# Causal mask of the score passes: part moved into constant rows of the Q and K operands, with new loads and waits

A Trainium2 kernel in raw Bass, reviewed for correctness before it was run.

## The reference

~~~python
import numpy as np
import jax
import jax.numpy as jnp
def _softmax(x, axis=-1):
    return jax.nn.softmax(x, axis=axis)
def _gelu(x):
    return jax.nn.gelu(x, approximate=True)
def _silu(x):
    return jax.nn.silu(x)
def _sigmoid(x):
    return jax.nn.sigmoid(x)
def _layernorm(x, axis=-1, eps=1e-05):
    m = jnp.mean(x, axis=axis, keepdims=True)
    v = jnp.var(x, axis=axis, keepdims=True)
    return (x - m) / jnp.sqrt(v + eps)
def _scatter_add(tgt, idx, src, axis=0):
    return tgt.at[idx].add(src)
def _segment_sum(src, seg, n):
    return jax.ops.segment_sum(src, seg, n)
kernel_name = 'mk_macaron_d2_jaxref_r8_bb349e'
def setup_inputs(seed: int=0):
    np.random.seed(seed)
    _w = jnp.asarray
    def _L0_attn_setup():
        import jax, jax.numpy as jnp
        import numpy as np
        import math
        IN_DIM = 128
        LATENT_DIM = 32
        OUT_DIM = 128
        def _kaiming(key, fan_out, fan_in):
            std = math.sqrt(2.0 / fan_in)
            return jax.random.normal(key, (fan_out, fan_in), dtype=jnp.float32) * std
        key = jax.random.key(seed)
        kx, kt, kp, kg = jax.random.split(key, 4)
        x = jax.random.normal(kx, (8, 512, IN_DIM), dtype=jnp.float32)
        W_theta = _kaiming(kt, LATENT_DIM, IN_DIM)
        W_phi = _kaiming(kp, LATENT_DIM, IN_DIM)
        W_g = _kaiming(kg, OUT_DIM, IN_DIM)
        return {'x': x, 'W_theta': W_theta, 'W_phi': W_phi, 'W_g': W_g}
    _L0_attn_in = _L0_attn_setup()
    def _L0_ffn_setup():
        import jax, jax.numpy as jnp
        import numpy as np
        D_IN, D_HID = (128, 512)
        def _ternary(key, shape):
            return jax.random.randint(key, shape, -1, 2).astype(jnp.float32)
        def _tlin(x, w, s):
            return jnp.einsum('bsi,oi->bso', x, w) * s
        key = jax.random.key(seed)
        ks = jax.random.split(key, 12)
        inv = lambda fan: 1.0 / np.sqrt(fan).astype(np.float32)
        return {'x': jax.random.normal(ks[0], (4, 256, D_IN), dtype=jnp.float32), 'w1_w': _ternary(ks[1], (D_HID, D_IN)), 'w1_s': jax.random.uniform(ks[2], (D_HID,), dtype=jnp.float32) * inv(D_IN), 'w2_w': _ternary(ks[3], (D_HID, D_IN)), 'w2_s': jax.random.uniform(ks[4], (D_HID,), dtype=jnp.float32) * inv(D_IN), 'h1_w': _ternary(ks[5], (D_HID, D_HID)), 'h1_s': jax.random.uniform(ks[6], (D_HID,), dtype=jnp.float32) * inv(D_HID), 'h2_w': _ternary(ks[7], (D_HID, D_HID)), 'h2_s': jax.random.uniform(ks[8], (D_HID,), dtype=jnp.float32) * inv(D_HID), 'w3_w': _ternary(ks[9], (D_IN, D_HID)), 'w3_s': jax.random.uniform(ks[10], (D_IN,), dtype=jnp.float32) * inv(D_HID)}
    _L0_ffn_in = _L0_ffn_setup()
    def _L1_attn_setup():
        import jax, jax.numpy as jnp
        import numpy as np
        NUM_HEADS = 16
        THETA = 10000.0
        def _rope(x, theta):
            S, d_k = (x.shape[1], x.shape[-1])
            k = jnp.arange(d_k // 2, dtype=jnp.float32)
            inv_freq = theta ** (-2.0 * k / d_k)
            ang = jnp.arange(S, dtype=jnp.float32)[:, None] * inv_freq
            cos = jnp.cos(ang)[None, :, None, :]
            sin = jnp.sin(ang)[None, :, None, :]
            x_even = x[..., 0::2]
            x_odd = x[..., 1::2]
            y_even = cos * x_even - sin * x_odd
            y_odd = sin * x_even + cos * x_odd
            y = jnp.stack([y_even, y_odd], axis=-1)
            return y.reshape(x.shape)
        key = jax.random.key(seed)
        ks = jax.random.split(key, 5)
        B, S, D = (2, 256, 128)
        std = 1.0 / np.sqrt(D)
        return {'in_features': jax.random.normal(ks[0], (B, S, D), dtype=jnp.float32), 'W_Q': jax.random.normal(ks[1], (D, D), dtype=jnp.float32) * std, 'W_K': jax.random.normal(ks[2], (D, D), dtype=jnp.float32) * std, 'W_V': jax.random.normal(ks[3], (D, D), dtype=jnp.float32) * std, 'W_O': jax.random.normal(ks[4], (D, D), dtype=jnp.float32) * std}
    _L1_attn_in = _L1_attn_setup()
    def _L1_ffn_setup():
        import jax, jax.numpy as jnp
        import numpy as np
        B, L, H = (8, 256, 128)
        E, K, R = (8, 2, 64)
        def _gates(cls_tok, Wr):
            logits = cls_tok @ Wr.T
            top_vals, top_idx = jax.lax.top_k(logits, K)
            neg_inf = jnp.full_like(logits, -jnp.inf)
            rows = jnp.arange(logits.shape[0])[:, None]
            masked = neg_inf.at[rows, top_idx].set(top_vals)
            return jax.nn.softmax(masked, axis=-1)
        key = jax.random.key(seed)
        k1, k2, k3, k4 = jax.random.split(key, 4)
        x = jax.random.normal(k1, (B, L, H), dtype=jnp.float32)
        Wr = jax.random.normal(k2, (E, H), dtype=jnp.float32) * (1.0 / np.sqrt(H))
        A = jax.random.normal(k3, (E, R, H), dtype=jnp.float32) * (1.0 / np.sqrt(H))
        Bw = jax.random.normal(k4, (E, H, R), dtype=jnp.float32) * (1.0 / np.sqrt(R))
        return {'x': x, 'Wr': Wr, 'A': A, 'Bw': Bw}
    _L1_ffn_in = _L1_ffn_setup()
    _d = {'L0_attn_x': _L0_attn_in['x'], 'L0_attn_W_theta': _L0_attn_in['W_theta'], 'L0_attn_W_phi': _L0_attn_in['W_phi'], 'L0_attn_W_g': _L0_attn_in['W_g'], 'L0_ffn_w1_w': _L0_ffn_in['w1_w'], 'L0_ffn_w1_s': _L0_ffn_in['w1_s'], 'L0_ffn_w2_w': _L0_ffn_in['w2_w'], 'L0_ffn_w2_s': _L0_ffn_in['w2_s'], 'L0_ffn_h1_w': _L0_ffn_in['h1_w'], 'L0_ffn_h1_s': _L0_ffn_in['h1_s'], 'L0_ffn_h2_w': _L0_ffn_in['h2_w'], 'L0_ffn_h2_s': _L0_ffn_in['h2_s'], 'L0_ffn_w3_w': _L0_ffn_in['w3_w'], 'L0_ffn_w3_s': _L0_ffn_in['w3_s'], 'L1_attn_W_Q': _L1_attn_in['W_Q'], 'L1_attn_W_K': _L1_attn_in['W_K'], 'L1_attn_W_V': _L1_attn_in['W_V'], 'L1_attn_W_O': _L1_attn_in['W_O'], 'L1_ffn_Wr': _L1_ffn_in['Wr'], 'L1_ffn_A': _L1_ffn_in['A'], 'L1_ffn_Bw': _L1_ffn_in['Bw']}
    _x0 = _d['L0_attn_x']
    _d['L0_attn_x'] = jax.random.normal(jax.random.fold_in(jax.random.key(seed), 1), (16, 256, 128), dtype=_x0.dtype)
    del _x0
    return _d
def reference(L0_attn_x, L0_attn_W_theta, L0_attn_W_phi, L0_attn_W_g, L0_ffn_w1_w, L0_ffn_w1_s, L0_ffn_w2_w, L0_ffn_w2_s, L0_ffn_h1_w, L0_ffn_h1_s, L0_ffn_h2_w, L0_ffn_h2_s, L0_ffn_w3_w, L0_ffn_w3_s, L1_attn_W_Q, L1_attn_W_K, L1_attn_W_V, L1_attn_W_O, L1_ffn_Wr, L1_ffn_A, L1_ffn_Bw):
    def _L0_attn_ref(x, W_theta, W_phi, W_g):
        import jax, jax.numpy as jnp
        import numpy as np
        import math
        IN_DIM = 128
        LATENT_DIM = 32
        OUT_DIM = 128
        def _kaiming(key, fan_out, fan_in):
            std = math.sqrt(2.0 / fan_in)
            return jax.random.normal(key, (fan_out, fan_in), dtype=jnp.float32) * std
        theta_x = jnp.einsum('bnf,lf->bnl', x, W_theta)
        phi_x = jnp.einsum('bnf,lf->bnl', x, W_phi)
        fun_g_x = jnp.einsum('bnf,of->bno', x, W_g)
        scale = 1.0 / math.sqrt(IN_DIM)
        att = jnp.einsum('bnl,bml->bnm', theta_x, phi_x) * scale
        return jnp.einsum('bnm,bmo->bno', att, fun_g_x)
    def _L0_ffn_ref(x, w1_w, w1_s, w2_w, w2_s, h1_w, h1_s, h2_w, h2_s, w3_w, w3_s):
        import jax, jax.numpy as jnp
        import numpy as np
        D_IN, D_HID = (128, 512)
        def _ternary(key, shape):
            return jax.random.randint(key, shape, -1, 2).astype(jnp.float32)
        def _tlin(x, w, s):
            return jnp.einsum('bsi,oi->bso', x, w) * s
        h = jax.nn.silu(_tlin(x, w1_w, w1_s)) * _tlin(x, w2_w, w2_s)
        h = jax.nn.gelu(_tlin(h, h1_w, h1_s), approximate=False)
        h = jax.nn.gelu(_tlin(h, h2_w, h2_s), approximate=False)
        return _tlin(h, w3_w, w3_s)
    def _L1_attn_ref(in_features, W_Q, W_K, W_V, W_O):
        import jax, jax.numpy as jnp
        import numpy as np
        NUM_HEADS = 16
        THETA = 10000.0
        def _rope(x, theta):
            S, d_k = (x.shape[1], x.shape[-1])
            k = jnp.arange(d_k // 2, dtype=jnp.float32)
            inv_freq = theta ** (-2.0 * k / d_k)
            ang = jnp.arange(S, dtype=jnp.float32)[:, None] * inv_freq
            cos = jnp.cos(ang)[None, :, None, :]
            sin = jnp.sin(ang)[None, :, None, :]
            x_even = x[..., 0::2]
            x_odd = x[..., 1::2]
            y_even = cos * x_even - sin * x_odd
            y_odd = sin * x_even + cos * x_odd
            y = jnp.stack([y_even, y_odd], axis=-1)
            return y.reshape(x.shape)
        B, S, D = in_features.shape
        H = NUM_HEADS
        d_k = D // H
        scale = 1.0 / np.sqrt(np.float32(d_k))
        q = jnp.einsum('kd,bsd->bsk', W_Q, in_features).reshape(B, S, H, d_k)
        k = jnp.einsum('kd,bsd->bsk', W_K, in_features).reshape(B, S, H, d_k)
        v = jnp.einsum('vd,bsd->bsv', W_V, in_features).reshape(B, S, H, d_k)
        q = _rope(q, THETA)
        k = _rope(k, THETA)
        q = q.transpose(0, 2, 1, 3)
        k = k.transpose(0, 2, 1, 3)
        v = v.transpose(0, 2, 1, 3)
        scores = jnp.einsum('bhqd,bhkd->bhqk', q, k) * scale
        causal = jnp.tril(jnp.ones((S, S), dtype=bool))
        scores = jnp.where(causal[None, None], scores, -jnp.inf)
        attn = jax.nn.softmax(scores, axis=-1)
        out = jnp.einsum('bhqk,bhkd->bhqd', attn, v)
        out = out.transpose(0, 2, 1, 3).reshape(B, S, D)
        return jnp.einsum('dv,bsv->bsd', W_O, out)
    def _L1_ffn_ref(x, Wr, A, Bw):
        import jax, jax.numpy as jnp
        import numpy as np
        B, L, H = (8, 256, 128)
        E, K, R = (8, 2, 64)
        def _gates(cls_tok, Wr):
            logits = cls_tok @ Wr.T
            top_vals, top_idx = jax.lax.top_k(logits, K)
            neg_inf = jnp.full_like(logits, -jnp.inf)
            rows = jnp.arange(logits.shape[0])[:, None]
            masked = neg_inf.at[rows, top_idx].set(top_vals)
            return jax.nn.softmax(masked, axis=-1)
        gates = _gates(x[:, 0, :], Wr)
        mid = jnp.einsum('blh,erh->belr', x, A)
        expert_out = jnp.einsum('belr,ehr->belh', mid, Bw)
        weighted = jnp.einsum('be,belh->blh', gates, expert_out)
        return x + weighted
    x = L0_attn_x
    x = x + 0.5 * _L0_ffn_ref(_layernorm(x, axis=-1), L0_ffn_w1_w, L0_ffn_w1_s, L0_ffn_w2_w, L0_ffn_w2_s, L0_ffn_h1_w, L0_ffn_h1_s, L0_ffn_h2_w, L0_ffn_h2_s, L0_ffn_w3_w, L0_ffn_w3_s)
    x = x + _L0_attn_ref(_layernorm(x, axis=-1), L0_attn_W_theta, L0_attn_W_phi, L0_attn_W_g)
    x = x + 0.5 * _L0_ffn_ref(_layernorm(x, axis=-1), L0_ffn_w1_w, L0_ffn_w1_s, L0_ffn_w2_w, L0_ffn_w2_s, L0_ffn_h1_w, L0_ffn_h1_s, L0_ffn_h2_w, L0_ffn_h2_s, L0_ffn_w3_w, L0_ffn_w3_s)
    x = x + 0.5 * _L1_ffn_ref(_layernorm(x, axis=-1), L1_ffn_Wr, L1_ffn_A, L1_ffn_Bw)
    x = x + _L1_attn_ref(_layernorm(x, axis=-1), L1_attn_W_Q, L1_attn_W_K, L1_attn_W_V, L1_attn_W_O)
    x = x + 0.5 * _L1_ffn_ref(_layernorm(x, axis=-1), L1_ffn_Wr, L1_ffn_A, L1_ffn_Bw)
    return x
_drawn_inputs = setup_inputs
def setup_inputs(seed=0):
    import zlib
    import numpy as np
    out = dict(_drawn_inputs(seed))
    spreads = {}
    factors = {}
    for name, (base, spread) in spreads.items():
        noise = np.random.default_rng([zlib.crc32(name.encode()), seed]).standard_normal(out[name].shape)
        drawn = base * np.exp(spread * noise) if base else spread * noise
        out[name] = jnp.asarray(drawn.astype(out[name].dtype))
    for name, factor in factors.items():
        out[name] = (out[name] * factor).astype(out[name].dtype)
    return out
~~~

## The kernel before

This version passed the check below.

Parts that the change does not touch are left out, as marked.

~~~python
from contextlib import ExitStack
from dataclasses import dataclass, field
import numpy as np
import concourse.bass as bass
from concourse import mybir
F32 = mybir.dt.float32
F32R = mybir.dt.float32r
BF16 = mybir.dt.bfloat16
ALU = mybir.AluOpType
ACT = mybir.ActivationFunctionType
AX = mybir.AxisListType.X
NB = 16
S = 256
D = 128
HID = 512
NC = 8
TC = 512
NH = 16
DHEAD = 8
EPS = 1e-5
NEG = -1.0e30
SCALE = float(1.0 / np.sqrt(np.float32(DHEAD)))
PARTS = [(0, 1024), (1024, 2048), (2048, 3072), (3072, 4352), (4352, 5632)]
NEEDED = (1, 3, 5)
# ... lines 25 to 45 left out
TAKES = {
# ... lines 47 to 56 left out
    "fuse": [("P", 0.25, 0.35), ("A", 0.2, 0.3)], "gram": [("P", 0.99, 1.06), ("A", 0.26, 0.36)],
    "half": [("P", 0.5, 0.57), ("A", 0.26, 0.36)], "fold": [("P", 0.5, 0.57), ("A", 0.26, 0.36)],
    "att0": [("P", 1.08, 1.15), ("V", 0.6, 0.68)],
    "table": [("P", 1.1, 1.3), ("V", 0.6, 0.68)], "logit": [("P", 0.37, 0.55), ("V", 0.85, 0.95)],
# ... lines 61 to 76 left out
HOPS = {"P": 0.06, "V": 0.04, "A": 0.04, "G": 0.08, "S": 0.05}
COMES = {"stat": [3.5], "cast_v": [5.6, 12.6], "cast_a": [7.1, 8.5, 10.6]}
BESIDE = ("norm",)
KINDS = {"up": "r", "hid": "r", "down": "r", "pass1": "h", "pass2": "h"}
TABLES = {"silu": "silu", "gelu": "gelu", "pass2": "exp"}
AHEAD = 0.0
KEPT = 4
QUEUED = 1.0
LEAD = 12
FILLED = 0.65
QUEUE = [(0, 0), (0, 1), (0, 2), (0, 3), (0, 4), (1, 0), (0, 5), (0, 6), (0, 7),
         (1, 1), (1, 2), (1, 3), (1, 4), (1, 5), (1, 6), (1, 7)]
class Ring:
# ... lines 90 to 92 left out
    def get(self, order):
        while True:
            for k in range(len(self.ids)):
                i = self.ids[(self.i + 1 + k) % len(self.ids)]
# ... lines 97 to 102 left out
class Order:
    def __init__(self):
# ... lines 105 to 119 left out
        self.ups = 0
        self.opened = False
        self.last_down = {}
        self.dead = []
# ... lines 124 to 217 left out
    def single(self):
        while True:
            ok = [b for b in range(6) if self.bank[b] is not None and self.left(self.bank[b]) <= self.clock["P"] + AHEAD]
            if ok:
# ... lines 222 to 225 left out
    def pair(self, eng):
        while True:
            for b in (4, 2, 0):
                if self.clock[eng] < self.clock["P"] + QUEUED and self.bank[b] is not None and self.bank[b + 1] is not None and self.left(self.bank[b] + self.bank[b + 1]) <= self.clock["P"] + AHEAD:
# ... lines 230 to 285 left out
    def stream(self, s):
        box = self.next_feed(s)
        while box:
# ... lines 289 to 295 left out
            if first:
# ... lines 297 to 306 left out
                self.put("mark", src=st)
                self.opened = True
            for j in range(4):
                if early:
# ... lines 311 to 379 left out
    def attn0(self, c, src):
# ... lines 381 to 392 left out
        mm = gm
        for name in ("half", "fold"):
            yield from self.until(mm.done)
            b, free = yield from sr.get(self)
# ... lines 397 to 620 left out
def build(nc, I, out):
    order = Order()
    with ExitStack() as ctx:
        def sb(name, shape, dt=F32):
            return ctx.enter_context(nc.sbuf_tensor(name, shape, dt))
        def sem(name):
            return ctx.enter_context(nc.semaphore(name))
        X = sb("X", [128, 32, D])
        IDN = sb("IDN", [128, 128])
        IDB = sb("IDB", [128, 128], BF16)
        IM = sb("IM", [128, 2, 128], BF16)
        MK = sb("MK", [128, 2, 2, 128], BF16)
        SC = sb("SC", [128, 17])
        TH = sb("TH", [32, 2, 128])
        PG = sb("PG", [128, 128])
        WR = sb("WR", [128, 8])
        WQ = sb("WQ", [128, 3, 128])
        WO = sb("WO", [128, 128])
        COS = sb("COS", [128, S])
        SIN = sb("SIN", [128, S])
        MHALF = sb("MHALF", [128, 4])
        ST = sb("ST", [128, 3, 4, 6])
        MV = sb("MV", [128, 3, 4, 2])
        VE = sb("VE", [128, 3, 4])
        RS = sb("RS", [128, 3, 4])
        NR = sb("NR", [128, 3, 4])
        XN = sb("XN", [128, 3, 4, 128])
        XT = sb("XT", [128, 2, TC])
        TOP = sb("TOP", [128, 2, 2, 8])
        WHO = sb("WHO", [128, 2, 2, 8], mybir.dt.uint32)
        BOTH = sb("BOTH", [1, 2, 2, 2], mybir.dt.uint32)
        DF = sb("DF", [128, 2, 2])
        TT = sb("TT", [128, 2, 2])
        GS = sb("GS", [128, 2, 2, 2])
        PT = sb("PT", [128, 8, 128])
        WT = sb("WT", [128, 2, 128])
        WB = sb("WB", [128, 2, 2, 128])
        FL = sb("FL", [128, 5])
        FS = sb("FS", [128, 6])
        FI = sb("FI", [1, 1], mybir.dt.int32)
        Y = sb("Y", [128, TC])
        AT = sb("AT", [128, 128])
        CG = sb("CG", [128, 2, 128])
        T1 = sb("T1", [128, 2, 128])
        T2 = sb("T2", [128, 2, 128])
        XP = sb("XP", [128, 2, TC])
        AE = XT[:, 0, :].rearrange("p (k d) -> p k d", k=4)
        BT = XT[:, 1, :].rearrange("p (k d) -> p k d", k=4)
        MASKS = XP[:, 0, :].rearrange("p (k d) -> p k d", k=4)
        RA = sb("RA", [128, 2, TC])
        MX = sb("MX", [128, 2, 4, NH])
        PK = sb("PK", [128, 2, 2, NH])
        HM = sb("HM", [128, 2, 2, NH], BF16)
        MT = sb("MT", [32, 2, S], BF16)
        def staged(stack, name, shape, dt=F32):
            return stack.enter_context(nc.sbuf_tensor(name, shape, dt))
# ... lines 677 to 679 left out
        VS = sb("VS", [128, 32, 128])
        CB = sb("CB", [128, 2, 3, TC], BF16)
        first = ExitStack()
        XH, XL, PH_, PL_ = {}, {}, {}, {}
# ... lines 684 to 686 left out
            for k in "ab":
                PH_[s, k] = staged(first, f"{k}h{s}", [128, 4 * TC], F32R)
                PL_[s, k] = staged(first, f"{k}l{s}", [128, 4 * TC], F32R)
        G = staged(first, "G", [128, 3, TC])
        WH = staged(first, "WH", [128, 5632], F32R)
        WL = staged(first, "WL", [128, 5632], F32R)
        first.close()
        QS, KS, VA = {}, {}, {}
        for n in range(KEPT):
            QS[n] = sb(f"QS{n}", [128, 8, S], BF16)
            KS[n] = sb(f"KS{n}", [128, 8, S], BF16)
            VA[n] = sb(f"VA{n}", [128, 2, NH, 32])
        PB = sb("PB", [128, 4, 3, 2, 128])
        OT = [sb(f"OT{n}", [128, 4, S]) for n in range(2)]
        VC = sb("VC", [128, 2, S])
        VQ = sb("VQ", [128, 2, 128])
        RC = sb("RC", [128, 2, NH])
        PSA = ctx.enter_context(nc.psum_tensor("PSA", [128, 8, 512], F32))
        DQ = nc.dram_tensor("dq", [NB, 6, 2, 8, 8, S], BF16)
        DKK = nc.dram_tensor("dk", [NB, 6, 2, 8, 8, S], BF16)
        s_w = [sem(f"s_w{i}") for i in range(5)]
        s_id, s_sc, s_rest = sem("s_id"), sem("s_sc"), sem("s_rest")
        s_x = [sem(f"s_x{i}") for i in range(NC)]
        s_dk = [[sem(f"s_dq{c}"), sem(f"s_dk{c}")] for c in range(2)]
        s_one = [sem(f"s_one{u}") for u in range(KEPT)]
        s_qs = [sem(f"s_qs{u}") for u in range(KEPT)]
        s_m = [sem(f"s_m{u}") for u in range(KEPT)]
        v_first = sem("v_first")
        a_hm, g_hm = sem("a_hm"), sem("g_hm")
        g_ve = sem("g_ve")
        s_out, p_up_right, p_flat, v_vq, a_vc = (sem(n) for n in ("s_out", "p_up_right", "p_flat", "v_vq", "a_vc"))
        p_xtf, p_up, p_hid, p_down, p_back = (sem(n) for n in ("p_xtf", "p_up", "p_hid", "p_down", "p_back"))
        p_xta, p_fuse, p_gram, p_half, p_fold, p_att0 = (
            sem(n) for n in ("p_xta", "p_fuse", "p_gram", "p_half", "p_fold", "p_att0"))
        p_logit, p_table, p_expert, p_xtp, p_qk = (sem(n) for n in ("p_logit", "p_table", "p_expert", "p_xtp", "p_qk"))
        p_value, p_max, p_pass1, p_pass2, p_weigh = (
            sem(n) for n in ("p_value", "p_max", "p_pass1", "p_pass2", "p_weigh"))
        p_proj, p_flag = sem("p_proj"), sem("p_flag")
        p_half_xt, p_half_logit, p_half_expert, a_half_xt, a_half_tanh = (
            sem(n) for n in ("p_half_xt", "p_half_logit", "p_half_expert", "a_half_xt", "a_half_tanh"))
        v_half_stat, v_half_ve, v_half_xn, v_half_top, v_half_df, v_half_who = (
            sem(n) for n in ("v_half_stat", "v_half_ve", "v_half_xn", "v_half_top", "v_half_df", "v_half_who"))
        g_half_rs = sem("g_half_rs")
        v_half_gate, v_half_one, v_half_wb = (sem(n) for n in ("v_half_gate", "v_half_one", "v_half_wb"))
        a_xh, a_silu, a_gelu, a_hi, a_y, a_wh = (sem(n) for n in ("a_xh", "a_silu", "a_gelu", "a_hi", "a_y", "a_wh"))
        a_xn, a_xt, a_fuse, a_gram, a_half, a_fold, a_tanh = (
            sem(n) for n in ("a_xn", "a_xt", "a_fuse", "a_gram", "a_half", "a_fold", "a_tanh"))
        a_xp, a_value, a_vexp, a_prob, a_ot, a_scan, a_cast = (
            sem(n) for n in ("a_xp", "a_value", "a_vexp", "a_prob", "a_ot", "a_scan", "a_cast"))
        v_stat, v_nr, v_xn, v_xl, v_h, v_lo, v_x = (
            sem(n) for n in ("v_stat", "v_nr", "v_xn", "v_xl", "v_h", "v_lo", "v_x"))
# ... lines 738 to 763 left out
        def emptied(w, steps):
            for st in steps:
# ... lines 766 to 790 left out
                elif st.name == "gram":
                    w.wait_ge(a_gram, m)
                elif st.name == "half":
                    w.wait_ge(a_half, m)
                elif st.name == "fold":
# ... lines 796 to 816 left out
                else:
                    assert False, st.name
        def wh_done(w, part):
            w.wait_ge(v_wh, 1 + (part > 3))
# ... lines 821 to 824 left out
        def tensor(e, w, steps, lo):
            def term(o, col, hi, low, part, first, last):
                e.matmul(o, WH[:, col:col + 128], hi, start=first, stop=False)
                if lo:
                    w.wait_ge(v_wl, NEEDED[part])
                    e.matmul(o, WL[:, col:col + 128], hi, start=False, stop=False)
                return e.matmul(o, WH[:, col:col + 128], low, start=False, stop=last)
            for st in steps:
                n, c, b, u, g = st.n, st.c, st.b, st.u, st.g
# ... lines 834 to 846 left out
                elif st.name == "up":
# ... lines 848 to 850 left out
                    emptied(w, st.emptied)
                    term(bank(b), 128 * j, XH[st.s][:, :], XL[st.s][:, :], 0, True, True).then_inc(p_up, 1)
                    emptied(w, st.emptied2)
                    term(bank(st.b2), 512 + 128 * j, XH[st.s][:, :], XL[st.s][:, :], 0, True, True).then_inc(p_up, 1)
                elif st.name == "hid":
                    H, L = PH_[st.s, "ab"[g]], PL_[st.s, "ab"[g]]
# ... lines 857 to 864 left out
                elif st.name == "down":
                    H, L = PH_[st.s, "a"], PL_[st.s, "a"]
# ... lines 867 to 878 left out
                elif st.name == "flag":
                    w.wait_ge(v_sec, 2)
                    w.wait_ge(g_c, 1)
                    emptied(w, st.emptied)
                    e.matmul(PSA[0:1, b, 0:1], FL[:, 0:1], FS[:, 5:6], start=True, stop=True).then_inc(p_flag, 1)
                elif st.name == "fuse":
                    w.wait_ge(s_rest, n_w4)
                    emptied(w, st.emptied)
                    e.matmul(PSA[:, b, 0:128], TH[:, 0, :], TH[:, 1, :], start=True, stop=True).then_inc(p_fuse, 1)
                elif st.name == "gram":
                    w.wait_ge(v_xn, st.src.n + 1)
                    w.wait_ge(g_xn, st.src.n + 1)
                    emptied(w, st.emptied)
                    for h in range(2):
                        for j in range(2):
                            R = XN[:, st.i, 2 * h + j, :]
                            t = e.matmul(PSA[:, b, 128 * h:128 * h + 128], R, R, start=(j == 0), stop=(j == 1))
                    t.then_inc(p_gram, 1)
                elif st.name == "half":
                    w.wait_ge(a_gram, st.src.n + 1)
                    w.wait_ge(s_rest, n_w4)
                    emptied(w, st.emptied)
                    for h in range(2):
                        t = e.matmul(PSA[:, b, 128 * h:128 * h + 128], CG[:, h, :], PG[:, :], start=True, stop=True)
                    t.then_inc(p_half, 1)
                elif st.name == "fold":
# ... lines 905 to 907 left out
                    for h in range(2):
                        t = e.matmul(PSA[:, b, 128 * h:128 * h + 128], AT[:, :], T1[:, h, :], start=True, stop=True)
                    t.then_inc(p_fold, 1)
                elif st.name == "att0":
# ... lines 912 to 914 left out
                    for k in range(4):
                        t = e.matmul(PSA[:, b, 128 * k:128 * k + 128], XT[:, st.x, 128 * k:128 * k + 128],
                                     T2[:, k // 2, :], start=True, stop=True)
                    t.then_inc(p_att0, 1)
                elif st.name == "logit":
# ... lines 920 to 922 left out
                    for h in range(2):
                        t = e.matmul(PSA[:, b, 8 * h:8 * h + 8],
                                     XT[:, st.x, 256 * h:256 * h + 1].to_broadcast([128, 128]), WR[:, :],
                                     start=True, stop=True)
                    t.then_inc(p_logit, 1)
                elif st.name == "half_xt":
# ... lines 929 to 933 left out
                elif st.name == "half_logit":
                    w.wait_ge(a_half_xt, n + 1)
                    emptied(w, st.emptied)
                    e.matmul(PSA[:, b, 0:8], XT[:, st.x, 0:1].to_broadcast([128, 128]), WR[:, :], start=True,
                             stop=True).then_inc(p_half_logit, 1)
                elif st.name == "half_expert":
                    w.wait_ge(v_half_wb, n + 1)
                    emptied(w, st.emptied)
                    for k in range(2):
                        t = e.matmul(PSA[:, b, 128 * k:128 * k + 128], XT[:, st.x, 128 * k:128 * k + 128],
                                     WB[:, st.i, 1, :], start=True, stop=True)
                    t.then_inc(p_half_expert, 1)
                elif st.name == "table":
                    w.wait_ge(s_rest, n_w4)
                    emptied(w, st.emptied)
                    for k in range(4):
                        R = slice(64 * st.x, 64 * st.x + 64)
                        t = e.matmul(PSA[:, b, 128 * k:128 * k + 128], AE[R, k, :], BT[R, k, :], start=True, stop=True)
                    t.then_inc(p_table, 1)
                elif st.name == "expert":
                    w.wait_ge(g_wb, 4 * st.src.n + 2 * st.h + 2)
                    emptied(w, st.emptied)
                    for k in range(2):
                        m = 256 * st.h + 128 * k
                        t = e.matmul(PSA[:, b, 128 * k:128 * k + 128], XT[:, st.x, m:m + 128], WB[:, st.i, st.h, :],
                                     start=True, stop=True)
                    t.then_inc(p_expert, 1)
                elif st.name == "qk":
                    w.wait_ge(a_xp, st.src.n + 1)
                    w.wait_ge(s_rest, n_w4)
                    emptied(w, st.emptied)
                    e.matmul(bank(b), WQ[:, g, :], XP[:, st.x, :], start=True, stop=True).then_inc(p_qk, 1)
                elif st.name == "value":
                    emptied(w, st.emptied)
                    for k in range(4):
                        t = e.matmul(PSA[:, b, 128 * k:128 * k + 128], XP[:, st.x, 128 * k:128 * k + 128], WQ[:, 2, :],
                                     start=True, stop=True)
                    t.then_inc(p_value, 1)
                elif st.name == "pass1":
                    K, Q = KS[u % KEPT], QS[u % KEPT]
                    w.wait_ge(s_qs[u % KEPT], 64 * (u // KEPT + 1))
                    w.wait_ge(g_c, 5)
                    emptied(w, st.emptied)
                    for k in range(2):
                        for h in range(2):
                            e.matmul(PSA[:, b + h, 0:384].rearrange("p (t k) -> p t k", t=3)[:, 0::2, 64 * k:128],
                                     IM[64 * h:64 * h + 64, k, :], MK[64 * h:64 * h + 64, k, :, 64 * k:128],
                                     start=(k == 0), stop=False, skip_group_check=True)
                    for h in range(2):
                        e.matmul(PSA[:, b + h, 0:128], Q[64 * h:64 * h + 48, g, 0:128], K[64 * h:64 * h + 48, g, 0:128],
                                 start=False, stop=False, skip_group_check=True)
                    for h in range(2):
                        t = e.matmul(PSA[:, b + h, 128:384], Q[64 * h:64 * h + 48, g, 128:256],
                                     K[64 * h:64 * h + 48, g, :], start=False, stop=True, skip_group_check=True)
                    t.then_inc(p_pass1, 1)
                elif st.name == "keep":
                    early = st.kind == "w"
                    if not early:
                        w.wait_ge(g_c, 5)
                    emptied(w, st.emptied)
                    for _ in range(st.x):
                        ID = IDN if early else IDB
                        e.matmul(PSA[:, b, 0:128], ID[:, :], ID[:, :], start=True, stop=True)
                elif st.name == "max_out":
                    w.wait_ge(g_hm, st.src.n + 1)
                    emptied(w, st.emptied)
                    T = PSA[0:32, b, 0:128].bitcast(BF16)
                    for k in range(2):
                        t = e.transpose(T[:, 128 * k:128 * k + 128], HM[:, k, :, :].rearrange("p m h -> p (m h)"),
                                        IDB[:, :])
                    t.then_inc(p_max, 1)
                elif st.name == "pass2":
                    K, Q = KS[u % KEPT], QS[u % KEPT]
                    w.wait_ge(s_m[u % KEPT], 32 * (u // KEPT + 1))
                    w.wait_ge(s_one[u % KEPT], 48)
                    emptied(w, st.emptied)
                    for k in range(2):
                        for h in range(2):
                            o = PSA[:, b + h, 0:384].rearrange("p (t q) -> p t q", t=3)
                            t = e.matmul(o[:, 1, :] if k else o[:, 0::2, :],
                                         K[64 * h:64 * h + 50, g, 128 * k:128 * k + 128],
                                         Q[64 * h:64 * h + 50, g, 128 * k:256], start=(k == 0), stop=True,
                                         skip_group_check=True)
                    t.then_inc(p_pass2, 1)
                elif st.name == "weigh":
                    V = VA[u % KEPT]
                    w.wait_ge(g_sel, 8 * u + 2 * g + 2)
                    w.wait_ge(a_vexp, u + 1)
                    emptied(w, st.emptied)
                    for k in range(2):
                        for v in range(4):
                            P = PB[:, (2 * g + v // 2) % 4, :, v % 2, :]
                            t = e.matmul(PSA[32 * v:32 * v + 32, b, 128 * k:256], V[:, k, 4 * g + v, :],
                                         P[:, 1, :] if k else P[:, 0::2, :], start=(k == 0), stop=(k == 1))
                    t.then_inc(p_weigh, 1)
                elif st.name == "upright":
                    w.wait_ge(a_ot, st.src.n + 1)
                    w.wait_ge(s_id, 16)
                    emptied(w, st.emptied)
                    for q in range(4):
                        t = e.transpose(PSA[:, b, 128 * q:128 * q + 128], OT[u % 2][:, q, 128 * st.h:128 * st.h + 128],
                                        IDN[:, :])
                    t.then_inc(p_up_right, 1)
                elif st.name == "flat":
                    w.wait_ge(v_vq, st.src.n + 1)
                    emptied(w, st.emptied)
                    for h in range(2):
                        t = e.transpose(PSA[:, b, 128 * h:128 * h + 128], VQ[:, h, :], IDN[:, :])
                    t.then_inc(p_flat, 1)
                elif st.name == "proj":
                    w.wait_ge(a_vc, st.src.n + 1)
                    emptied(w, st.emptied)
                    for k in range(2):
                        t = e.matmul(PSA[:, b, 128 * k:128 * k + 128], VC[:, u % 2, 128 * k:128 * k + 128], WO[:, :],
                                     start=True, stop=True)
                    t.then_inc(p_proj, 1)
        def vector(e, w):
            for st in order.steps:
# ... lines 1052 to 1099 left out
                elif st.name == "expert":
                    w.wait_ge(p_expert, n + 1)
                    w.wait_ge(v_x, ages[id(st)])
                    half = X[:, 4 * c + 2 * st.h:4 * c + 2 * st.h + 2, :].rearrange("p a d -> p (a d)")
                    e.tensor_tensor(half, PSA[:, b, 0:256], half, ALU.add).then_inc(v_x, 1)
                elif st.name == "att0":
                    w.wait_ge(p_att0, n + 1)
                    w.wait_ge(v_x, ages[id(st)])
                    e.tensor_tensor(chunk(c), bank(b), chunk(c), ALU.add).then_inc(v_x, 1)
                elif st.name == "proj":
                    w.wait_ge(p_proj, n + 1)
                    w.wait_ge(v_x, ages[id(st)])
                    half = X[:, 2 * u:2 * u + 2, :].rearrange("p a d -> p (a d)")
                    e.tensor_tensor(half, PSA[:, b, 0:256], half, ALU.add).then_inc(v_x, 1)
                elif st.name == "cast_v":
                    a, z = PARTS[st.j]
# ... lines 1116 to 1195 left out
                elif st.name == "half_expert":
                    w.wait_ge(p_half_expert, n + 1)
                    w.wait_ge(v_x, ages[id(st)])
                    half = X[:, 2 * u:2 * u + 2, :].rearrange("p a d -> p (a d)")
                    e.tensor_tensor(half, PSA[:, b, 0:256], half, ALU.add).then_inc(v_x, 1)
                elif st.name == "qk":
                    w.wait_ge(p_qk, n + 1)
                    w.wait_ge(s_rest, n_w4)
                    w.wait_ge(g_rest, 2 * n)
                    for k, T in enumerate((COS, SIN)):
                        T = T[:, :].rearrange("p (o s) -> p o s", o=1).to_broadcast([128, 2, S])
# ... lines 1207 to 1226 left out
                elif st.name == "upright":
                    O = bank(b).rearrange("p (m r) -> p m r", r=32)
# ... lines 1229 to 1236 left out
        def scalar(e, w):
            for st in order.steps:
# ... lines 1239 to 1292 left out
                elif st.name == "fuse":
                    w.wait_ge(p_fuse, n + 1)
                    e.activation(AT[:, :], PSA[:, b, 0:128], ACT.Copy, scale=float(1.0 / np.sqrt(128.0))).then_inc(
                        a_fuse, 1)
                elif st.name == "gram":
                    w.wait_ge(p_gram, n + 1)
                    e.activation(CG[:, :, :].rearrange("p h d -> p (h d)"), PSA[:, b, 0:256], ACT.Copy).then_inc(
                        a_gram, 1)
                elif st.name == "half":
                    w.wait_ge(p_half, n + 1)
                    e.activation(T1[:, :, :].rearrange("p h d -> p (h d)"), PSA[:, b, 0:256], ACT.Copy).then_inc(
# ... lines 1304 to 1309 left out
                        a_fold, 1)
                elif st.name == "tanh":
                    w.wait_ge(v_df, st.src.n + 1)
                    e.activation(TT[:, i, :], DF[:, i, :], ACT.Tanh, scale=0.5).then_inc(a_tanh, 1)
                elif st.name == "xtp":
                    w.wait_ge(p_xtp, n + 1)
                    w.wait_ge(g_c, 5)
                    for s in st.emptied2:
                        w.wait_ge(p_value, s.n + 1)
                    e.activation(XP[:, st.x, :], bank(b), ACT.Copy).then_inc(a_xp, 1)
                elif st.name in ("cast0", "cast1"):
                    k = 2 * n + (1 if st.name == "cast0" else 2)
                    if st.name == "cast0":
                        w.wait_ge(g_turn, n + 1)
                        w.wait_ge(s_dk[(c - 1) % 2][g], n_dk * ((c + 1) // 2))
                    else:
                        w.wait_ge(g_rest, 2 * n + 1)
                    e.activation(CB[:, g, k - 2 * n - 1, :], RA[:, 0, :], ACT.Copy).then_inc(a_cast, 1)
                elif st.name == "value":
                    w.wait_ge(p_value, n + 1)
                    w.wait_ge(a_scan, 5)
                    e.activation(VS[:, 4 * c:4 * c + 4, :].rearrange("p k d -> p (k d)"), bank(b),
                                 ACT.Copy).then_inc(a_value, 1)
                elif st.name == "vexp":
                    w.wait_ge(a_value, st.src.n + 1)
                    w.wait_ge(s_one[u % KEPT], 48)
                    for s in st.emptied:
                        if s.name == "weigh":
                            w.wait_ge(p_weigh, s.n + 1)
                    e.activation(VA[u % KEPT][:, :, :, 0:8],
                                 VS[:, 2 * u:2 * u + 2, :].rearrange("p k (h d) -> p k h d", h=NH),
                                 ACT.Copy).then_inc(a_vexp, 1)
                elif st.name == "pass2":
                    w.wait_ge(p_pass2, n + 1)
                    ffns_dead(w, 2)
                    for s in st.emptied2:
                        w.wait_ge(p_weigh, s.n + 1)
                    e.activation(PB[:, n % 4, :, :, :].rearrange("p t l q -> p l t q"),
                                 PSA[:, b:b + 2, 0:384].rearrange("p l (t q) -> p l t q", t=3), ACT.Exp,
                                 scale=SCALE).then_inc(a_prob, 1)
                elif st.name == "peak":
                    w.wait_ge(v_peak, n + 1)
                    for s in st.emptied:
                        w.wait_ge(p_max, s.n + 1)
                    e.activation(HM[:, :, 0, :], PK[:, u % 2, :, :], ACT.Copy, scale=-1.0).then_inc(a_hm, 1)
                elif st.name == "weigh":
                    w.wait_ge(p_weigh, n + 1)
                    ffns_dead(w, 2)
                    for s in st.emptied2:
                        w.wait_ge(p_up_right, s.n + 1)
                    e.activation(OT[u % 2][:, g, :], PSA[:, b, 0:256], ACT.Copy).then_inc(a_ot, 1)
# ... lines 1361 to 1365 left out
        def gpsimd(e, w):
# ... lines 1367 to 1369 left out
            for st in order.steps:
# ... lines 1371 to 1387 left out
                elif st.name == "masks":
                    w.wait_ge(s_id, 16)
                    e.tensor_copy(IDB[:, :], IDN[:, :])
                    w.wait_ge(s_rest, n_w4)
                    e.tensor_copy(IM[:, :, :].rearrange("p a q -> p (a q)"),
                                  MASKS[:, 0:2, :].rearrange("p a q -> p (a q)")).then_inc(g_c, 1)
                    for k in range(2):
                        t = e.tensor_copy(MK[:, :, k, :], MASKS[:, 2:4, :])
                    t.then_inc(g_c, 1)
                elif st.name == "peak":
# ... lines 1398 to 1424 left out
                elif st.name == "pass2":
                    P = PB[:, n % 4, 0:2, :, :].rearrange("p t l q -> p (t l) q")
# ... lines 1427 to 1429 left out
        def sync(e, w):
# ... lines 1431 to 1441 left out
                e.dma_start(dst, I[src]).then_inc(s_rest, 16)
            for T, src in ((COS, "cos"), (SIN, "sin")):
                e.dma_start(T[:, :], I[src]).then_inc(s_rest, 16)
            places = ((slice(0, 3), slice(3, 6, 2), slice(4, 5)), (slice(2, 5), slice(0, 6, 5), slice(1, 2)))
            def spread(st, part):
                for h in range(2):
                    to = (DQ, DKK)[st.g][2 * st.c + h, places[st.g][part]].rearrange("t l w g s -> (l w g) t s")
                    m = to.shape[1]
                    e.dma_start(to, CB[:, st.g, part, S * h:S * h + S].rearrange("p (o s) -> p o s", o=1).to_broadcast(
                        [128, m, S])).then_inc(s_dk[st.c % 2][st.g], 16)
            for st in order.steps:
                n, c, u = st.n, st.c, st.u
                if st.name == "cast0":
                    w.wait_ge(a_cast, 2 * n + 1)
                    spread(st, 0)
                elif st.name == "cast1":
                    w.wait_ge(a_cast, 2 * n + 2)
                    spread(st, 1)
                elif st.name == "rest1":
                    w.wait_ge(g_rest, 2 * n + 2)
                    spread(st, 2)
                elif st.name == "ones":
                    ffns_dead(w, st.x)
                    e.dma_start(VA[st.i][:, :, :, :].rearrange("p k h r -> p (k h r)"), I["ones"]).then_inc(
                        s_one[st.i], 16)
                    for m in range(2):
                        e.dma_start(KS[st.i][48 + m:113 + m:64, :, :].rearrange("p g s -> p (g s)").bitcast(F32),
                                    I["rows"][m]).then_inc(s_one[st.i], 16)
                elif st.name == "reloc":
                    for side in range(2):
                        w.wait_ge(s_dk[c % 2][side], n_dk * (c // 2 + 1))
                    for s in st.emptied:
                        if s.name == "pass2":
                            w.wait_ge(p_pass2, s.n + 1)
                    for T, src in ((KS, DKK), (QS, DQ)):
                        for h in range(2):
                            e.dma_start(T[u % KEPT][64 * h:64 * h + 48, :, :].rearrange("p g s -> p (g s)"),
                                        src[u, :, h].rearrange("t w g s -> t w (g s)")).then_inc(s_qs[u % KEPT], 16)
                elif st.name == "max_out":
                    w.wait_ge(v_mt, n + 1)
                    for m in range(2):
                        e.dma_start(QS[u % KEPT][48 + m:113 + m:64, :, :],
                                    MT[16 * m:16 * m + 16, u % 2, :]).then_inc(s_m[u % KEPT], 16)
                elif st.name == "store":
                    w.wait_ge(v_x, ages[id(st)])
                    e.dma_start(xout[:, 4 * c:4 * c + 4, :], X[:, 4 * c:4 * c + 4, :]).then_inc(s_out, 16)
                elif st.name == "half_store":
                    w.wait_ge(v_x, ages[id(st)])
                    e.dma_start(xout[:, 2 * u:2 * u + 2, :], X[:, 2 * u:2 * u + 2, :]).then_inc(s_out, 16)
            w.wait_ge(s_out, 16 * (NC + 2))
        block = ctx.enter_context(nc.Block())
        split = next(i for i, st in enumerate(order.steps) if st.name == "mark")
        @block.sync
        def _(e):
            sync(e, Once(e))
        @block.tensor
        def _(e):
            w = Once(e)
            tensor(e, w, order.steps[:split], True)
            w.wait_ge(v_flag, 1)
            some = e.value_load(FI[0:1, 0:1], min_val=0, max_val=128)
            with e.If(some < 1):
                tensor(e, Once(e, w.seen), order.steps[split:], False)
            with e.Else():
                tensor(e, Once(e, w.seen), order.steps[split:], True)
        @block.vector
        def _(e):
# ... lines 1509 to 1515 left out
def kernel(**inputs):
    import concourse.bacc as bacc
    from concourse.bass_utils import run_bass_kernel_spmd
    w = {k: np.ascontiguousarray(v) for k, v in inputs.items()}
    T = lambda a: np.ascontiguousarray(a.T)
    def rows(a):
        return np.ascontiguousarray(a.reshape(-1, 128, a.shape[1]).transpose(1, 0, 2).reshape(128, -1))
    arrays = {"x": w["L0_attn_x"]}
    arrays["w5"] = np.concatenate([T(w["L0_ffn_w1_w"]), T(w["L0_ffn_w2_w"]), rows(T(w["L0_ffn_h1_w"])),
                                   rows(T(w["L0_ffn_h2_w"])), rows(T(w["L0_ffn_w3_w"]))], axis=1)
    arrays["sc"] = np.concatenate([w[f"L0_ffn_{n}_s"].reshape(-1, 128).T for n in ("w1", "w2", "h1", "h2", "w3")],
                                  axis=1)
    arrays["th"] = np.stack([w["L0_attn_W_phi"], w["L0_attn_W_theta"]], axis=1)
    arrays["pg"] = T(w["L0_attn_W_g"])
    arrays["wr"] = T(w["L1_ffn_Wr"])
    arrays["ae"] = rows(w["L1_ffn_A"].reshape(512, 128)).reshape(128, 4, 128)
    arrays["bt"] = rows(w["L1_ffn_Bw"].transpose(0, 2, 1).reshape(512, 128)).reshape(128, 4, 128)
    order = np.arange(128).reshape(8, 2, 8).transpose(1, 2, 0).reshape(-1)
    q, k = w["L1_attn_W_Q"], w["L1_attn_W_K"]
    arrays["wq"] = np.stack([q[order].T, k[order].T, w["L1_attn_W_V"].T], axis=1)
    arrays["wo"] = T(w["L1_attn_W_O"])
    f32 = np.float32
    arrays["ident"] = np.eye(128, dtype=f32)
    rows2 = np.arange(128).reshape(2, 64)
    both = lambda a: np.concatenate([a[rows2].transpose(1, 0, 2)] * 2, axis=0)
    arrays["masks"] = np.concatenate([both(np.eye(128, dtype=f32)), both(np.triu(np.full((128, 128), NEG, f32), 1))],
                                     axis=1)
    arrays["ones"] = np.ones((128, 1024), f32)
    arrays["rows"] = np.stack([np.full((2, 1024), v, np.uint32) for v in (0x3F803F80, 0xBF80BF80)]).view(f32)
    inv = (f32(10000.0) ** (f32(-2.0) * np.arange(4, dtype=f32) / f32(8))).astype(f32)
    ang = np.arange(S, dtype=f32)[:, None] * inv
    d = order % 8
    arrays["cos"] = np.cos(ang).astype(f32)[:, d // 2].T
    arrays["sin"] = (np.sin(ang).astype(f32)[:, d // 2] * np.where(d % 2, f32(-1), f32(1))).T
    arrays = {k: np.ascontiguousarray(v) for k, v in arrays.items()}
    nc = bacc.Bacc("TRN2", target_bir_lowering=False, num_devices=1)
    I = {k: nc.dram_tensor(f"in_{k}", v.shape, mybir.dt.from_np(v.dtype), kind="ExternalInput").ap()
         for k, v in arrays.items()}
    out = nc.dram_tensor("out_0", (NB, S, D), F32, kind="ExternalOutput").ap()
    build(nc, I, out)
    r = run_bass_kernel_spmd(nc, [{f"in_{k}": v for k, v in arrays.items()}], core_ids=[0])
    return r.results[0]["out_0"]
~~~

## The change

Pass 1 adds the causal mask to the scores with identity-times-mask matmuls. The change narrows these to the two 64-wide sub-blocks on each diagonal. The far sub-block (earlier 64 queries against later 64 keys of a diagonal block) is masked by two extra contraction rows holding a key indicator and a NEG query row. The max-correction rows move down by two partitions. The constants are loaded once per kept slot and tracked by a new semaphore, so pass 1 waits only for what it reads.

~~~diff
--- before.py
+++ after.py
@@ -708,8 +708,9 @@
         s_id, s_sc, s_rest = sem("s_id"), sem("s_sc"), sem("s_rest")
         s_x = [sem(f"s_x{i}") for i in range(NC)]
         s_dk = [[sem(f"s_dq{c}"), sem(f"s_dk{c}")] for c in range(2)]
         s_one = [sem(f"s_one{u}") for u in range(KEPT)]
+        s_far = [sem(f"s_far{u}") for u in range(KEPT)]
         s_qs = [sem(f"s_qs{u}") for u in range(KEPT)]
         s_m = [sem(f"s_m{u}") for u in range(KEPT)]
         v_first = sem("v_first")
         a_hm, g_hm = sem("a_hm"), sem("g_hm")
@@ -971,21 +972,22 @@
                     t.then_inc(p_value, 1)
                 elif st.name == "pass1":
                     K, Q = KS[u % KEPT], QS[u % KEPT]
                     w.wait_ge(s_qs[u % KEPT], 64 * (u // KEPT + 1))
+                    w.wait_ge(s_far[u % KEPT], 64)
                     w.wait_ge(g_c, 5)
                     emptied(w, st.emptied)
                     for k in range(2):
                         for h in range(2):
-                            e.matmul(PSA[:, b + h, 0:384].rearrange("p (t k) -> p t k", t=3)[:, 0::2, 64 * k:128],
-                                     IM[64 * h:64 * h + 64, k, :], MK[64 * h:64 * h + 64, k, :, 64 * k:128],
+                            e.matmul(PSA[:, b + h, 0:384].rearrange("p (t k) -> p t k", t=3)[:, 0::2, 64 * k:64 * k + 64],
+                                     IM[64 * h:64 * h + 64, k, :], MK[64 * h:64 * h + 64, k, :, 64 * k:64 * k + 64],
                                      start=(k == 0), stop=False, skip_group_check=True)
                     for h in range(2):
-                        e.matmul(PSA[:, b + h, 0:128], Q[64 * h:64 * h + 48, g, 0:128], K[64 * h:64 * h + 48, g, 0:128],
+                        e.matmul(PSA[:, b + h, 0:128], Q[64 * h:64 * h + 50, g, 0:128], K[64 * h:64 * h + 50, g, 0:128],
                                  start=False, stop=False, skip_group_check=True)
                     for h in range(2):
-                        t = e.matmul(PSA[:, b + h, 128:384], Q[64 * h:64 * h + 48, g, 128:256],
-                                     K[64 * h:64 * h + 48, g, :], start=False, stop=True, skip_group_check=True)
+                        t = e.matmul(PSA[:, b + h, 128:384], Q[64 * h:64 * h + 50, g, 128:256],
+                                     K[64 * h:64 * h + 50, g, :], start=False, stop=True, skip_group_check=True)
                     t.then_inc(p_pass1, 1)
                 elif st.name == "keep":
                     early = st.kind == "w"
                     if not early:
@@ -1004,16 +1006,15 @@
                     t.then_inc(p_max, 1)
                 elif st.name == "pass2":
                     K, Q = KS[u % KEPT], QS[u % KEPT]
                     w.wait_ge(s_m[u % KEPT], 32 * (u // KEPT + 1))
-                    w.wait_ge(s_one[u % KEPT], 48)
                     emptied(w, st.emptied)
                     for k in range(2):
                         for h in range(2):
                             o = PSA[:, b + h, 0:384].rearrange("p (t q) -> p t q", t=3)
                             t = e.matmul(o[:, 1, :] if k else o[:, 0::2, :],
-                                         K[64 * h:64 * h + 50, g, 128 * k:128 * k + 128],
-                                         Q[64 * h:64 * h + 50, g, 128 * k:256], start=(k == 0), stop=True,
+                                         K[64 * h:64 * h + 52, g, 128 * k:128 * k + 128],
+                                         Q[64 * h:64 * h + 52, g, 128 * k:256], start=(k == 0), stop=True,
                                          skip_group_check=True)
                     t.then_inc(p_pass2, 1)
                 elif st.name == "weigh":
                     V = VA[u % KEPT]
@@ -1331,9 +1332,9 @@
                     e.activation(VS[:, 4 * c:4 * c + 4, :].rearrange("p k d -> p (k d)"), bank(b),
                                  ACT.Copy).then_inc(a_value, 1)
                 elif st.name == "vexp":
                     w.wait_ge(a_value, st.src.n + 1)
-                    w.wait_ge(s_one[u % KEPT], 48)
+                    w.wait_ge(s_one[u % KEPT], 16)
                     for s in st.emptied:
                         if s.name == "weigh":
                             w.wait_ge(p_weigh, s.n + 1)
                     e.activation(VA[u % KEPT][:, :, :, 0:8],
@@ -1463,11 +1464,12 @@
                 elif st.name == "ones":
                     ffns_dead(w, st.x)
                     e.dma_start(VA[st.i][:, :, :, :].rearrange("p k h r -> p (k h r)"), I["ones"]).then_inc(
                         s_one[st.i], 16)
-                    for m in range(2):
-                        e.dma_start(KS[st.i][48 + m:113 + m:64, :, :].rearrange("p g s -> p (g s)").bitcast(F32),
-                                    I["rows"][m]).then_inc(s_one[st.i], 16)
+                    for T, a, z in ((KS, 0, 4), (QS, 4, 6)):
+                        for h in range(2):
+                            e.dma_start(T[st.i][64 * h + 48:64 * h + 48 + z - a, :, :].rearrange(
+                                "p g s -> p (g s)").bitcast(F32), I["rows"][a:z, :]).then_inc(s_far[st.i], 16)
                 elif st.name == "reloc":
                     for side in range(2):
                         w.wait_ge(s_dk[c % 2][side], n_dk * (c // 2 + 1))
                     for s in st.emptied:
@@ -1479,9 +1481,9 @@
                                         src[u, :, h].rearrange("t w g s -> t w (g s)")).then_inc(s_qs[u % KEPT], 16)
                 elif st.name == "max_out":
                     w.wait_ge(v_mt, n + 1)
                     for m in range(2):
-                        e.dma_start(QS[u % KEPT][48 + m:113 + m:64, :, :],
+                        e.dma_start(QS[u % KEPT][50 + m:115 + m:64, :, :],
                                     MT[16 * m:16 * m + 16, u % 2, :]).then_inc(s_m[u % KEPT], 16)
                 elif st.name == "store":
                     w.wait_ge(v_x, ages[id(st)])
                     e.dma_start(xout[:, 4 * c:4 * c + 4, :], X[:, 4 * c:4 * c + 4, :]).then_inc(s_out, 16)
@@ -1540,9 +1542,14 @@
     both = lambda a: np.concatenate([a[rows2].transpose(1, 0, 2)] * 2, axis=0)
     arrays["masks"] = np.concatenate([both(np.eye(128, dtype=f32)), both(np.triu(np.full((128, 128), NEG, f32), 1))],
                                      axis=1)
     arrays["ones"] = np.ones((128, 1024), f32)
-    arrays["rows"] = np.stack([np.full((2, 1024), v, np.uint32) for v in (0x3F803F80, 0xBF80BF80)]).view(f32)
+    far = np.zeros((6, 4, 64), f32)
+    far[0, 1] = far[1, 3] = far[2] = 1.0
+    far[3] = -1.0
+    far[4, 0] = far[5, 2] = NEG
+    half = (np.tile(far.reshape(6, S), (1, 8)).view(np.uint32) + 0x8000 >> 16).astype(np.uint16)
+    arrays["rows"] = half.view(f32)
     inv = (f32(10000.0) ** (f32(-2.0) * np.arange(4, dtype=f32) / f32(8))).astype(f32)
     ang = np.arange(S, dtype=f32)[:, None] * inv
     d = order % 8
     arrays["cos"] = np.cos(ang).astype(f32)[:, d // 2].T
~~~

## The check

The check is the build for the chip, then a run in the instruction-level simulator with its race detector on. The run must end, and the outputs must be finite and agree with the reference within bounds. The ways it can end:

A. it passes
B. a data race: two accesses to the same memory (SBUF, PSUM or DRAM) that nothing orders, a PSUM bank conflict among them
C. a semaphore race: a wait that different increments can meet, or an increment or clear that is not ordered with a wait and can change what the wait sees
D. deadlock or hang: instructions wait on each other for ever, whether the build finds the cycle, the simulator stops, or the run times out
E. NaN or inf turns up in an output or on the way
F. wrong values: finite, but they differ from the reference by more than the check allows
G. a read of memory that was never written or still holds another tile's data, or an access out of bounds
H. the build refuses the kernel: no space, an operand or instruction that the hardware rules do not allow, or a check of the builder such as low-precision accumulation
I. the chip stops the program with an error

## The review, before the run

**Row layout.** `far` reshapes to [6, 256]. KS rows 48..51 receive `rows[0:4]`: indicator of keys 64..127, indicator of keys 192..255, +1, -1. QS rows 48..49 receive `rows[4:6]`: NEG on queries 0..63, then NEG on queries 128..191. Rows 50 and 51 of QS come from `QS[u % KEPT][50 + m:115 + m:64, :, :]`, which is partitions 50/114 and 51/115. They pair with K's +1 and -1, the same pairing that 48 and 49 had before. `reloc` writes only `64 * h:64 * h + 48`, so the constants survive every reuse of a slot.

**Mask coverage in pass 1.**
- The k=0 matmul now writes columns 0:64 and 256:320. The k=1 matmul writes 64:128 and 320:384.
- For queries 0..63 against keys 64..127, IM contributes 0 and row 48 contributes NEG.
- Queries 128..191 against keys 192..255 get NEG from row 49.
- Queries 128..255 against keys 0..127 get 0: Q row 48 is zero there, and K row 49 is zero for those keys.
- Queries 64..127 against keys 0..63 get 0 from both.

The mask is complete and nothing allowed is masked.

**PSUM written-bits.** The k=0 matmul with `start=True` clears the bits of the whole 2 KiB bank. This is the zero region of the Trainium skill's page "PSUM — Partial Sum Buffer". The k=1 matmul then lands on cleared columns and overwrites. The Q·K matmul over 0:128 finds every bit set and adds. In 128:384, the first 128 columns are clear and overwrite, while the rest add. The old version already relied on this for columns 128:256.

**Uninitialised reads.** Pass 1 reads rows up to `64 * h + 50`, so it never touches rows 50 and 51 before `max_out` writes them. Pass 2 reads 52 rows, all written by then. `max_out` and pass 1 touch disjoint rows.

**Semaphore counts.** `s_far` gets four DMAs of 16 per slot, and the wait is 64. `s_one` keeps only the VA load, and `vexp` waits 16. `s_qs` (64 per reloc) and `s_m` (32 per unit) are unchanged. Pass 2 drops `s_one`; its K constants are covered because the same engine waited on `s_far` in pass 1 of the same slot.

**Reuse of QS in flight.** `max_out` of u+4 follows pass 1 of u+4, which follows the reloc that waits on `p_pass2`. Pass 2 of u is therefore finished before rows 50 and 51 change.

**Least trusted place: the `ones` step.** It now also writes QS, which overlays the FFN buffers, and pass 1 now depends on it.
- One slot takes 3 × 4096 = 12288 bytes. XH, XL and the four PH/PL tiles of one stream appear to take 36864 bytes, which is exactly three slots. QS, KS and VA of one slot then lie in one stream's region, so `ffns_dead(w, st.x)` protects QS as it did KS and VA.
- `reloc` has no `ffns_dead` wait of its own, so its writes into the same QS bytes need the earlier `ones` wait on the sync queue. With `ones` ahead of `reloc`, a pass 1 that can pass `s_qs` has its constants already issued. No cycle appears. The placement code itself is not shown.

**Shapes and dtypes.** `np.tile` gives 6 × 2048, and the uint16 array viewed as f32 is 6 × 1024. Each DMA is [4, 1024] or [2, 1024] on both sides. `+` binds tighter than `>>`, so the rounding is right: NEG becomes 0xF14A, with no overflow. Matmul operands are [64, 2, 64] into [128, 2, 64]. Contractions of 50 and 52 rows at partitions 0 and 64 stay inside a 64-row half.

**Numerics.** For allowed pairs the new rows add only zeros. In pass 2 the far block reaches Exp near -3.5e29 and gives 0. The existing select afterwards still handles the near triangle. NEG is finite in bf16.

**Semaphore budget.** Four more are allocated; the visible count stays below the 256 on the core, of which some are reserved.

Chances: A 0.91, B 0.02, C 0.01, D 0.02, E 0.005, F 0.015, G 0.01, H 0.01, I 0.
Forecast: A.

## The result

The version passed the check. It also gave the right result on a Trainium2 chip.

## Which parts matter

Each of these was run through the same check:

- the change without its part at lines 975 to 987 (from `w.wait_ge(g_c, 5)`) of the kernel before: failed with a semaphore race ("SemaphoreRace: The program ends on core 0 but no engine of the core is ordered after these semaphore increments. Wait for each on core 0 before the program ends (a plain Pool drain also waits for Pool's own DMAs): /   semaphore $124 s_far0: SP (I-133) (incremented it to 16), SP (I-134) (incremented it to 32), SP (I-135) (incremented it to 48), SP (I-136) (incremented it to 64) /   semaphore $125 s_far1: SP (I-138) (incremented it to 16), SP (I-139) (incremented it to 32), SP (I-140) (incremented it to 48), SP (I-141) (incremented it to 64)")
- the change without its part at lines 1014 to 1335 (from `K[64 * h:64 * h + 50, g, 128 * k:128 * k + 128],`) of the kernel before: deadlocked ("DeadlockException: Deadlock detected! / simulate(): machine quiescent with 42 timeline(s) still parked — deadlock: /   core 0 I-13792: parked on SemWait { wait: SyncWait { sync_type: semaphore, id: 186, ant_name: Some("a_hi"), wait_mode: sem_ge_imm, wait_value: Some(185), wait_reg: None }, receive_overhead_ns: 7 }")
- the change without its part at lines 1467 to 1469 (from `for m in range(2):`) of the kernel before: was refused by the build ("AssertionError: in_.size() = 1024, out.size() = 2048 in_.shape = (1024,), out.shape = (2, 1024) /   line 1561, in kernel: build(nc, I, out) /   line 1495, in build: @block.sync")

## Why

The change moves one sub-block of each diagonal block of the causal mask from mask matmuls into two contraction rows. It needs the new rows to carry exactly those sub-blocks, to be in place before they are read, and not to be overwritten.

**Mask.** `far[0, 1] = far[1, 3] = far[2] = 1.0` puts the key indicators for 64..127 and 192..255 in K rows 48 and 49. `far[4, 0] = far[5, 2] = NEG` puts NEG on queries 0..63 and 128..191 in Q rows 48 and 49. Their products are exactly the two blocks that the narrowed `64 * k:64 * k + 64` columns no longer reach. The two blocks need two rows. A single shared row would also put NEG on queries 128..191 against keys 64..127, which are allowed pairs (not run).

**Written-bits.** The first mask matmul, `start=(k == 0)`, now writes fewer columns. The k=1 matmul must therefore overwrite columns 64:128 and 320:384. It does so because a starting matmul clears the bits of the whole 2 KiB bank, as the Trainium skill's page "PSUM — Partial Sum Buffer" states. With clearing limited to the written columns, old contents would be added in wherever their bits were still set.

**Order and counts.** The `ones` step issues four DMAs per slot on `s_far`, 16 each, and pass 1 has `w.wait_ge(s_far[u % KEPT], 64)`. The run without the pass 1 part was refused with a semaphore race. Its message prints `s_far0` and `s_far1` each rising 16, 32, 48, 64 with no engine ordered after them at the end of the program. The wait in pass 1 is thus what orders the program's end after these increments. By the code it also orders the constants ahead of both passes, since pass 2 dropped its own wait and runs on the same engine.

**The lowered wait.** `s_one` now receives only the VA load, 16 per slot in the shown code. The run without the part at 1014 to 1335 kept 48 in `vexp` and also kept 50 rows in pass 2. It deadlocked.
- In the sync stream `ones` adds 16. In the scalar stream `vexp` asks for 48, which nothing shown can reach.
- ScalarE then stops there and its later increments never come.
- The printed instruction waits for `a_hi` at 185, a semaphore that by its name belongs to ScalarE. The message does not print `s_one`, so this chain is read from the code.

**Array and DMA.** `I["rows"]` became six rows of 1024 floats. With the old loop kept, the build refused `in_.shape = (1024,), out.shape = (2, 1024)`. Host array and load had to change together.

**Row placement.** `max_out` moves to `50 + m:115 + m:64`, matching K's +1 and -1 in rows 50 and 51, and pass 2 widens to 52. `reloc` stops at row 48 of each half, so constants loaded once outlive every reuse of the slot. With `max_out` left at 48, the NEG rows would be overwritten from the slot's first unit on, and no load shown would fill Q rows 50 and 51 (not run). Pass 1 reads only rows below 50 of each half, so it does not touch the rows that `max_out` fills later.

**Not settled.** The narrowed columns, the 52-row width and the dropped `s_one` wait in pass 2 were not tried one by one. `ffns_dead` and the order of `ones` and `reloc` steps lie in lines left out. For the new writes into QS, the evidence is the clean race detector on the full version.

## On a chip

The version also gave the right result on a Trainium2 chip, so values are not left open for that run. The mask now leans on the whole-bank clear of written-bits, which the PSUM skill page reports as measured on trn2, with wrong numbers and no error when bits are wrong. The k=0 mask matmul became narrower, while k=1 keeps its 64 columns per block. No timing of either version is shown.

## The review in hindsight

The forecast was right. The deciding steps were the block-by-block mask coverage, the statement that columns 64:128 land on cleared bits, and the counts: "`s_far` gets four DMAs of 16 per slot, and the wait is 64" and "`vexp` waits 16". Two runs with parts left out bear on those counts: the printed increments climb to 64, and keeping 48 deadlocked.

One check was missing. The review treated the `s_far` wait only as protection for reads. It did not ask whether every new semaphore's increments are ordered before the program ends, which is the rule the first partial run broke. Here the pass 1 wait satisfies it.

The least trusted place, QS overlaying the FFN buffers, was argued from sizes and the known `ffns_dead` call, and the review said that the placement code was not shown. The clean race check agrees with it.

## What to carry to other kernels

When loads move from one semaphore to another, recount every waiter of both: a wait left above the new total never ends, as the run that kept 48 showed, and a wait left below it can pass before all the loads have landed. Check also that some engine is ordered after the full count of each new semaphore that DMAs raise before the program ends, because the checker refuses DMA increments that nothing is ordered after. When a starting matmul is narrowed, check which later matmuls into the rest of the bank now overwrite instead of add, and that the bits they rely on are cleared: on trn2 the clear covers the whole bank for the quadrants written, including the bits of any other group open there.
